# Rotary embedding of the Q/K projections: rotated in place in the projection banks (and the SBUF staging area for the last tile), with the bank-release waits re-based

A Trainium2 kernel in raw Bass, reviewed for correctness before it was run.

## The reference

~~~python
import numpy as np
import jax
import jax.numpy as jnp
def _softmax(x, axis=-1):
    return jax.nn.softmax(x, axis=axis)
def _gelu(x):
    return jax.nn.gelu(x, approximate=True)
def _silu(x):
    return jax.nn.silu(x)
def _sigmoid(x):
    return jax.nn.sigmoid(x)
def _layernorm(x, axis=-1, eps=1e-05):
    m = jnp.mean(x, axis=axis, keepdims=True)
    v = jnp.var(x, axis=axis, keepdims=True)
    return (x - m) / jnp.sqrt(v + eps)
def _scatter_add(tgt, idx, src, axis=0):
    return tgt.at[idx].add(src)
def _segment_sum(src, seg, n):
    return jax.ops.segment_sum(src, seg, n)
kernel_name = 'mk_decoder_preln_d1_seqx_r8_ddc3aa'
def setup_inputs(seed: int=0):
    np.random.seed(seed)
    _w = jnp.asarray
    def _rec_inputs():
        import jax
        import jax.numpy as jnp
        _rk = jax.random.key(seed)
        x = -7.109e-05 + 0.9999 * jax.random.normal(jax.random.fold_in(_rk, 1), (2, 256, 512), jnp.float32)
        _lenS = 256 - jax.random.randint(jax.random.fold_in(_rk, 7), (2,), 0, max(1, 256 // 4) + 1, jnp.int32)
        _lenS2 = 512 - jax.random.randint(jax.random.fold_in(_rk, 8), (2,), 0, max(1, 512 // 4) + 1, jnp.int32)
        _ctx_4096P = jax.random.normal(jax.random.fold_in(_rk, 11), (2, 16, 512), jnp.float32)
        _ctx_4096c = jax.random.dirichlet(jax.random.fold_in(_rk, 511), 0.3 * jnp.ones((16,), jnp.float32), (2, 512))
        _ctx_4096t = jnp.einsum('bsk,bkd->bsd', _ctx_4096c, _ctx_4096P)
        _ctx_4096t = _ctx_4096t * jax.lax.rsqrt(jnp.mean(jnp.square(_ctx_4096t)) + 1e-12) * 0.953939
        ctx_4096 = -2.6191e-05 + 0.999952 * (_ctx_4096t + 0.3 * jax.random.normal(jax.random.fold_in(_rk, 611), (2, 512, 512), jnp.float32))
        return (x, ctx_4096)
    x, ctx_4096 = _rec_inputs()
    def _L0_attn_setup():
        import jax, jax.numpy as jnp
        import numpy as np
        import math
        B, T, D_IN, D_OUT = (2, 256, 512, 512)
        N_HEADS, N_KV = (32, 8)
        HEAD_DIM = D_OUT // N_HEADS
        GROUP_SIZE = N_HEADS // N_KV
        ROPE_BASE = 500000.0
        CTX = 256
        def _rope_tables(head_dim, base, seq_len):
            inv_freq = 1.0 / base ** (jnp.arange(0, head_dim, 2, dtype=jnp.float32) / head_dim)
            t = jnp.arange(seq_len, dtype=jnp.float32)
            freqs = jnp.einsum('i,j->ij', t, inv_freq)
            return (jnp.cos(freqs), jnp.sin(freqs))
        def _apply_rope(x, cos, sin):
            x1, x2 = jnp.split(x, 2, axis=-1)
            c = cos[None, None]
            s = sin[None, None]
            return jnp.concatenate([x1 * c - x2 * s, x1 * s + x2 * c], axis=-1)
        key = jax.random.key(seed)
        ks = jax.random.split(key, 5)
        scale = 0.02
        return {'x': jax.random.normal(ks[0], (B, T, D_IN), dtype=jnp.float32), 'Wq': jax.random.normal(ks[1], (D_IN, D_OUT), dtype=jnp.float32) * scale, 'Wk': jax.random.normal(ks[2], (D_IN, N_KV * HEAD_DIM), dtype=jnp.float32) * scale, 'Wv': jax.random.normal(ks[3], (D_IN, N_KV * HEAD_DIM), dtype=jnp.float32) * scale, 'Wo': jax.random.normal(ks[4], (D_OUT, D_OUT), dtype=jnp.float32) * scale}
    _L0_attn_all = _L0_attn_setup()
    _L0_attn_in = {k: v for k, v in _L0_attn_all.items() if k in ('Wq', 'Wk', 'Wv', 'Wo')}
    del _L0_attn_all
    def _L0_xattn_setup():
        import jax, jax.numpy as jnp
        import numpy as np
        TEXT_DIM = 512
        FEATURE_DIM = 512
        def _xavier_uniform(key, shape):
            fan_in, fan_out = (shape[1], shape[0])
            limit = float(np.sqrt(6.0 / (fan_in + fan_out)))
            return jax.random.uniform(key, shape, jnp.float32, -limit, limit)
        key = jax.random.key(seed)
        k1, k2, k3, k4 = jax.random.split(key, 4)
        text = jax.random.normal(k1, (8, 256, TEXT_DIM), jnp.float32)
        features = jax.random.normal(k2, (8, 72, FEATURE_DIM), jnp.float32)
        Wq = _xavier_uniform(k3, (FEATURE_DIM, TEXT_DIM))
        bq = jnp.zeros((FEATURE_DIM,), jnp.float32)
        Wk = _xavier_uniform(k4, (FEATURE_DIM, FEATURE_DIM))
        bk = jnp.zeros((FEATURE_DIM,), jnp.float32)
        return {'text': text, 'features': features, 'Wq': Wq, 'bq': bq, 'Wk': Wk, 'bk': bk}
    _L0_xattn_all = _L0_xattn_setup()
    _L0_xattn_in = {k: v for k, v in _L0_xattn_all.items() if k in ('Wq', 'bq', 'Wk', 'bk')}
    del _L0_xattn_all
    def _L0_ffn_setup():
        import jax, jax.numpy as jnp
        import numpy as np
        EPS = 1e-05
        def _bitlinear(x, w):
            scale = jnp.mean(jnp.abs(w))
            q = jnp.round(jnp.clip(w / (scale + EPS), -1.0, 1.0))
            deq = q * scale
            return x @ deq.T
        key = jax.random.key(seed)
        k1, k2, k3, k4 = jax.random.split(key, 4)
        B, S, H, I = (4, 256, 512, 1376)
        return {'hidden_states': jax.random.normal(k1, (B, S, H), dtype=jnp.float32), 'w_gate': jax.random.normal(k2, (I, H), dtype=jnp.float32) * 0.02, 'w_up': jax.random.normal(k3, (I, H), dtype=jnp.float32) * 0.02, 'w_down': jax.random.normal(k4, (H, I), dtype=jnp.float32) * 0.02}
    _L0_ffn_all = _L0_ffn_setup()
    _L0_ffn_in = {k: v for k, v in _L0_ffn_all.items() if k in ('w_gate', 'w_up', 'w_down')}
    del _L0_ffn_all
    return {'x': x, 'ctx_4096': ctx_4096, 'L0_attn_Wq': _L0_attn_in['Wq'], 'L0_attn_Wk': _L0_attn_in['Wk'], 'L0_attn_Wv': _L0_attn_in['Wv'], 'L0_attn_Wo': _L0_attn_in['Wo'], 'L0_xattn_Wq': _L0_xattn_in['Wq'], 'L0_xattn_bq': _L0_xattn_in['bq'], 'L0_xattn_Wk': _L0_xattn_in['Wk'], 'L0_xattn_bk': _L0_xattn_in['bk'], 'L0_ffn_w_gate': _L0_ffn_in['w_gate'], 'L0_ffn_w_up': _L0_ffn_in['w_up'], 'L0_ffn_w_down': _L0_ffn_in['w_down']}
def reference(x, ctx_4096, L0_attn_Wq, L0_attn_Wk, L0_attn_Wv, L0_attn_Wo, L0_xattn_Wq, L0_xattn_bq, L0_xattn_Wk, L0_xattn_bk, L0_ffn_w_gate, L0_ffn_w_up, L0_ffn_w_down):
    import jax
    import jax.numpy as jnp
    def _L0_attn_ref(x, Wq, Wk, Wv, Wo):
        import jax, jax.numpy as jnp
        import numpy as np
        import math
        B, T, D_IN, D_OUT = (2, 256, 512, 512)
        N_HEADS, N_KV = (32, 8)
        HEAD_DIM = D_OUT // N_HEADS
        GROUP_SIZE = N_HEADS // N_KV
        ROPE_BASE = 500000.0
        CTX = 256
        def _rope_tables(head_dim, base, seq_len):
            inv_freq = 1.0 / base ** (jnp.arange(0, head_dim, 2, dtype=jnp.float32) / head_dim)
            t = jnp.arange(seq_len, dtype=jnp.float32)
            freqs = jnp.einsum('i,j->ij', t, inv_freq)
            return (jnp.cos(freqs), jnp.sin(freqs))
        def _apply_rope(x, cos, sin):
            x1, x2 = jnp.split(x, 2, axis=-1)
            c = cos[None, None]
            s = sin[None, None]
            return jnp.concatenate([x1 * c - x2 * s, x1 * s + x2 * c], axis=-1)
        b, t, _ = x.shape
        cos, sin = _rope_tables(HEAD_DIM, ROPE_BASE, t)
        q = (x @ Wq).reshape(b, t, N_HEADS, HEAD_DIM).transpose(0, 2, 1, 3)
        k = (x @ Wk).reshape(b, t, N_KV, HEAD_DIM).transpose(0, 2, 1, 3)
        v = (x @ Wv).reshape(b, t, N_KV, HEAD_DIM).transpose(0, 2, 1, 3)
        q = _apply_rope(q, cos, sin)
        k = _apply_rope(k, cos, sin)
        k_h = jnp.repeat(k, GROUP_SIZE, axis=1)
        v_h = jnp.repeat(v, GROUP_SIZE, axis=1)
        scores = jnp.einsum('bhqd,bhkd->bhqk', q, k_h) / math.sqrt(HEAD_DIM)
        causal = jnp.triu(jnp.ones((t, t), dtype=bool), k=1)
        scores = jnp.where(causal[None, None], jnp.finfo(scores.dtype).min, scores)
        attn = jax.nn.softmax(scores, axis=-1)
        ctx = jnp.einsum('bhqk,bhkd->bhqd', attn, v_h)
        ctx = ctx.transpose(0, 2, 1, 3).reshape(b, t, D_OUT)
        return ctx @ Wo
    def _L0_xattn_ref(text, features, Wq, bq, Wk, bk):
        import jax, jax.numpy as jnp
        import numpy as np
        TEXT_DIM = 512
        FEATURE_DIM = 512
        def _xavier_uniform(key, shape):
            fan_in, fan_out = (shape[1], shape[0])
            limit = float(np.sqrt(6.0 / (fan_in + fan_out)))
            return jax.random.uniform(key, shape, jnp.float32, -limit, limit)
        Q = jnp.einsum('btx,dx->btd', text, Wq) + bq
        K = jnp.einsum('bpx,dx->bpd', features, Wk) + bk
        scale = 1.0 / jnp.sqrt(jnp.asarray(K.shape[-1], K.dtype))
        scores = jnp.einsum('btd,bpd->btp', Q, K) * scale
        attn = jax.nn.softmax(scores, axis=-1)
        attended = jnp.einsum('btp,bpd->btd', attn, features)
        return attended
    def _L0_ffn_ref(hidden_states, w_gate, w_up, w_down):
        import jax, jax.numpy as jnp
        import numpy as np
        EPS = 1e-05
        def _bitlinear(x, w):
            scale = jnp.mean(jnp.abs(w))
            q = jnp.round(jnp.clip(w / (scale + EPS), -1.0, 1.0))
            deq = q * scale
            return x @ deq.T
        gate = _bitlinear(hidden_states, w_gate)
        up = _bitlinear(hidden_states, w_up)
        inter = gate * up
        out = _bitlinear(inter, w_down)
        return out
    x = x + _L0_attn_ref(_layernorm(x, axis=-1), L0_attn_Wq, L0_attn_Wk, L0_attn_Wv, L0_attn_Wo)
    x = x + _L0_xattn_ref(_layernorm(x, axis=-1), ctx_4096, L0_xattn_Wq, L0_xattn_bq, L0_xattn_Wk, L0_xattn_bk)
    x = x + _L0_ffn_ref(_layernorm(x, axis=-1), L0_ffn_w_gate, L0_ffn_w_up, L0_ffn_w_down)
    return x
_drawn_inputs = setup_inputs
def setup_inputs(seed=0):
    import zlib
    import numpy as np
    out = dict(_drawn_inputs(seed))
    spreads = {'L0_xattn_bq': (0.0, 0.417), 'L0_xattn_bk': (0.0, 0.8)}
    factors = {'L0_attn_Wq': 8.0, 'L0_attn_Wk': 8.0}
    for name, (base, spread) in spreads.items():
        noise = np.random.default_rng([zlib.crc32(name.encode()), seed]).standard_normal(out[name].shape)
        drawn = base * np.exp(spread * noise) if base else spread * noise
        out[name] = jnp.asarray(drawn.astype(out[name].dtype))
    for name, factor in factors.items():
        out[name] = (out[name] * factor).astype(out[name].dtype)
    return out
~~~

## The kernel before

This version passed the check below.

Parts that the change does not touch are left out, as marked.

~~~python
from contextlib import ExitStack
import numpy as np
import concourse.bass as bass
from concourse import mybir
F32 = mybir.dt.float32
F32R = mybir.dt.float32r
F16 = mybir.dt.float16
BF16 = mybir.dt.bfloat16
ALU = mybir.AluOpType
ACT = mybir.ActivationFunctionType
AX = mybir.AxisListType
P = 128
B, T, D = 2, 256, 512
TT = B * T // P
KD = D // P
HEADS, KV, DH = 32, 8, 16
GROUP = HEADS // KV
NG = B * KV
CTX = 512
PT = CTX // P
INNER = 1376
IT = 11
LAST = INNER - (IT - 1) * P
QK = (HEADS + KV) * DH
QKV = QK + KV * DH
WARM_UP = 4
MASKED = -1.0e30
LOWEST = -3.0e38
MAXIMA = 2 * GROUP
EPS = 1e-5
ROUND = 1.5 * 2.0 ** 23
INTER_SCALE = 1.0 / 16
def inner_rows(it):
    return P if it < IT - 1 else LAST
def decoder_layer(nc, x_d, ctx_d, ctxT_d, wqkv_d, wo_d, xwq_d, xwk_d, bq_d, bk_d,
                  gate_d, up_d, down_d, ident_d, mask_d, rope_d, out_d):
    stack = ExitStack()
    with stack:
        def sb(name, shape, dt=F32, where=stack):
            return where.enter_context(nc.sbuf_tensor(name, shape, dt))
# ... lines 41 to 45 left out
        def sem(name):
            return stack.enter_context(nc.semaphore(name))
# ... lines 48 to 148 left out
        ps = stack.enter_context(nc.psum_tensor("ps", [P, 8, D], F32))
        x_in = [sem(f"x_in{t}") for t in range(TT)]
        ident_in = sem("ident_in")
        wqkv_in = [sem(f"wqkv_in{k}") for k in range(KD)]
        const_in, xw_in, wo_in, raw_in = (
            sem("const_in"), sem("xw_in"), sem("wo_in"), sem("raw_in"))
        ctxT_in, ctx_in = [sem(f"ctxT_in{b}") for b in range(B)], [sem(f"ctx_in{b}") for b in range(B)]
        m_placed = [sem("m_placed0"), sem("m_placed1")]
        up_in = [sem(f"up_in{k}") for k in range(KD)]
        out_stored = sem("out_stored")
        consts_set, bkbc_set, stack_set = sem("consts_set"), sem("bkbc_set"), sem("stack_set")
        bkq_set = sem("bkq_set")
        dot_ready, c_ready, neground_set = sem("dot_ready"), sem("c_ready"), sem("neground_set")
        var_ready, rstd_ready, xn_ready = sem("var_ready"), sem("rstd_ready"), sem("xn_ready")
        shift_ready = sem("shift_ready")
        xnT_ps, xnT_sb, xnT_low = sem("xnT_ps"), sem("xnT_sb"), sem("xnT_low")
        w_high, w_low_done = sem("w_high"), sem("w_low_done")
        qkv_ps, rope_read, roped_ready, v_sb = (
            sem("qkv_ps"), sem("rope_read"), sem("roped_ready"), sem("v_sb"))
        hi_ready, lo_ready = sem("hi_ready"), sem("lo_ready")
        stT_ps, stT_act = sem("stT_ps"), sem("stT_act")
        side_full = [sem(f"side_full{s}") for s in range(4)]
        side_read = [sem(f"side_read{s}") for s in range(4)]
        column_ps, column_read = sem("column_ps"), sem("column_read")
        v_act = sem("v_act")
        split_hi, split_lo, evacuated_hi = sem("split_hi"), sem("split_lo"), sem("evacuated_hi")
        smax_ps, max_done, mT_ps, m_sb = sem("smax_ps"), sem("max_done"), sem("mT_ps"), sem("m_sb")
        sT_ps, exp_done, causal_done = sem("sT_ps"), sem("exp_done"), sem("causal_done")
        pv_ps, pv_sb, oT_ps, norm_done = sem("pv_ps"), sem("pv_sb"), sem("oT_ps"), sem("norm_done")
        abs_done, inv_ready, pool_whole, dve_whole, tern_ready = (
            sem("abs_done"), sem("inv_ready"), sem("pool_whole"), sem("dve_whole"), sem("tern_ready"))
        tot_ready, dve_step = sem("tot_ready"), sem("dve_step")
        xnb_ready, hT_hi = sem("xnb_ready"), sem("hT_hi")
        gate_ps, up_ps, gate_sb, inter_ready, in_hi_ready, in_lo_ready = (
# ... lines 183 to 187 left out
        TILE_BANK = (0, 5, 6, 0)
        ST_BANKS = (5, 1, 6, 2)
        def qkv_bank(t, e):
            return bank(((1, 2), (3, 4), (7, 4))[t][e])
        NST = 5
        def st_bank(s):
            return ST_BANKS[s % len(ST_BANKS)]
        def st_evacuated(eng, s):
            if s >= 2 * NST:
                wait_side_read(eng, "st", s)
                return
            eng.wait_ge(stT_act, s + 1)
        def st_target(s):
            t, n = divmod(s, NST)
            if n < KV // 2:
                return qsT[t // 2][:, 4 * n:4 * n + 4, (t % 2) * P:(t % 2 + 1) * P]
            return ksT[:, 0:4, t * P:(t + 1) * P]
        PAIRED = (0, 2, 1, 3, 4, 6, 5, 7)
# ... lines 206 to 216 left out
        CH = [0, 4, 8, 13]
        POOL_CHUNKS = [(0, 0), (0, 1), (0, 2), (1, 0), (1, 1), (1, 2), (1, 3), (2, 0)]
        DVE_CHUNKS = [(w, c) for w in range(3) for c in range(len(chunks(w))) if (w, c) not in POOL_CHUNKS]
# ... lines 220 to 226 left out
        BESIDE = [
# ... lines 228 to 251 left out
        AFTER = [("cc", 3), ("wo", 2), ("tern", 2, 3), ("tern", 2, 4), ("ffn", 0), ("n2", 2), ("wo", 3),
# ... lines 253 to 260 left out
        COLUMN_AT = {17: ("sum", 2), 11: ("sum", 1), 3: ("sum", 0), 13: ("dot",)}
        EARLY = 3
        ST_ON_ACT = (11, 12, 13, 14, 15, 16, 18)
        UP_LOADS, CTX_LOAD, DOWN_LOADS = {4: (0, 1), 5: (2, 3)}, 8, {11: (0,), 12: (1,), 13: (2, 3)}
        COLUMNS = sorted(COLUMN_AT)
# ... lines 266 to 272 left out
        SIDE_BANKS = (6, 7, 0, 1)
# ... lines 274 to 278 left out
                used[s] += 1
        maxima_read, bank0_used = {}, {}
        for it in range(NG + 1):
            for slot in range(3 if it < NG else 1):
                for piece in beside(it, slot):
                    in_bank0 = piece in BANK0
                    if in_bank0:
                        maxima_read[piece] = max(MAXIMA * it + (GROUP if slot else 0), 1)
                    take_banks([piece], (2 if in_bank0 else 0,))
                if slot == 0:
                    bank0_used[it] = used[2]
        take_banks(beside(NG, 1) + beside(NG, 2) + [p for it in range(NG + 1, NG + 4) for slot in range(3)
                                                    for p in beside(it, slot)], (2, 3, 0))
        take_banks(AFTER, (1, 0))
        proj_place = up_q[:, :, :].rearrange("p a b -> p (a b)").bitcast(F32)[:, 0:QK]
        def side_bank(*piece):
            return ps[:, SIDE_BANKS[side_at[piece][0]], :]
        def wait_side(eng, *piece):
            s, n = side_at[piece]
            eng.wait_ge(side_full[s], n + 1)
        def wait_side_read(eng, *piece):
            s, n = side_at[piece]
            eng.wait_ge(side_read[s], n + 1)
        split = {"wo": (wo, xwq_r, wo_r), "ctxT": (ctxT[1], ctxT1_hi, ctxT1_r), "ctx": (ctx_n[1], ctx1_hi, ctx_n1_r)}
        SPLITS = [p[1:] for p in [q for step in BESIDE for slot in step for q in slot] + AFTER if p[0] == "high"]
        EVACUATED = [p for p in [q for step in BESIDE for slot in step for q in slot] + AFTER
                     if p[0] == "a" or p[0:2] == ("xT", 1) or p in (("cc", 2), ("cc", 3), ("g", 1, 0), ("g", 1, 1), ("xpT", 2), ("xpT", 3))]
        def wait_split(eng, name):
            eng.wait_ge(split_lo, 1 + max(n for n, s in enumerate(SPLITS) if s[0] == name))
        def low_part(name):
            return split[name][2]
        def side_done(*piece):
            return side_read[side_at[piece][0]]
        def whole(eng, unit, w, c):
# ... lines 313 to 316 left out
            v = raw[0:rows, at:at + n]
            unit.tensor_scalar(v, v, inv[0:rows, w:w + 1], ROUND, ALU.mult, ALU.add
                               ).then_inc(pool_whole if unit is nc.gpsimd else dve_whole, 1)
        block = stack.enter_context(nc.Block())
        @block.sync
        def _(sp):
# ... lines 323 to 374 left out
            for t in range(TT):
                b, q = divmod(t, 2)
                sp.wait_ge(out_ready, t + 1)
                sp.dma_start(out_d[b, q * P:(q + 1) * P, :], x[:, t, :]).then_inc(out_stored, 16)
            sp.wait_ge(out_stored, 16 * TT)
        @block.gpsimd
        def _(pool):
            nc.gpsimd.memset(neghalf[:, :], -0.5).then_inc(consts_set, 1)
            nc.gpsimd.memset(ones[:, :], 1.0).then_inc(consts_set, 1)
            nc.gpsimd.memset(vaug[:, :, :, DH:2 * DH], 1.0).then_inc(consts_set, 1)
            pool.wait_ge(consts_set, 3)
            def root(n):
# ... lines 387 to 392 left out
            for s in range(2):
                nc.gpsimd.memset(stk[:, s, HEADS:HEADS + KV, 0, 0:1], -1.0).then_inc(stack_set, 1)
            root(0)
            def w_low(k):
# ... lines 397 to 412 left out
            pool.wait_ge(xw_in, 32)
            nc.gpsimd.tensor_scalar(bkq[:, :], xwq[:, 0, :], bqk[:, 1, 0:1], None, ALU.mult).then_inc(bkq_set, 1)
            for k in range(1, KD):
                nc.gpsimd.tensor_scalar(bkq_term, xwq[:, k, :], bqk[:, 1, k:k + 1], None, ALU.mult
                                        ).then_inc(bkq_set, 1)
                pool.wait_ge(bkq_set, 2 * k)
                nc.gpsimd.tensor_tensor(bkq[:, :], bkq[:, :], bkq_term, ALU.add).then_inc(bkq_set, 1)
                pool.wait_ge(bkq_set, 2 * k + 1)
            def side(pieces):
                for piece in pieces:
                    if piece[0] == "whole":
                        whole(pool, nc.gpsimd, *piece[1:])
                    if piece[0] in ("wo", "xo"):
                        root(norm_no(1 if piece[0] == "wo" else 2, piece[1]))
            for it in range(NG + 4):
                i = it - 2
                if 0 <= i < NG:
                    pool.wait_ge(exp_done, i + 1)
                    for first in (0, 4 * T):
                        width = T if first == 0 else P
                        v = prob[:, i % 2, first:first + GROUP * width].rearrange(
                            "p (h q) -> p h q", h=GROUP)[:, :, 0:P]
# ... lines 435 to 440 left out
        def _(act):
            act.dma_start(rope[:, :, :, :], rope_d).then_inc(const_in, 16)
            act.dma_start(maskf[:, P:2 * P], mask_d).then_inc(const_in, 16)
            act.dma_start(bqk[:, 0, :], bq_d).then_inc(const_in, 16)
            act.dma_start(bqk[:, 1, :], bk_d).then_inc(const_in, 16)
            def tile_T(t):
                act.wait_ge(xnT_ps, t + 1)
                nc.scalar.copy((xnT if t == 0 else xnT_r)[:, :, t * P:(t + 1) * P],
                               bank(TILE_BANK[t]).rearrange("p (k q) -> p k q", k=KD)).then_inc(xnT_sb, 1)
            def heads_high(t, e):
                act.wait_ge(roped_ready, 2 * t + e + 1)
                if t >= 2:
                    act.wait_ge(stT_ps, NST * (t - 1))
                else:
                    act.wait_ge(stack_set, 4)
                r = roped[:, t % 2, :].rearrange("p (h d) -> p h d", d=DH)
                s = stk[:, t % 2, :, :, :].bitcast(F32R)
                if e == 0:
                    nc.scalar.copy(s[:, 0:HEADS, 1:3, :],
                                   r[:, 0:HEADS, :].unsqueeze(2).broadcast_to([P, HEADS, 2, DH])
                                   ).then_inc(hi_ready, 1)
                else:
                    nc.scalar.copy(s[:, HEADS:, 1:4:2, :],
                                   r[:, HEADS:, :].unsqueeze(2).broadcast_to([P, KV, 2, DH])
                                   ).then_inc(hi_ready, 1)
            def stacks(lo, hi):
                for s in range(lo, hi):
                    act.wait_ge(stT_ps, s + 1)
                    nc.scalar.copy(st_target(s), bank(st_bank(s)).rearrange("p (a q) -> p a q", a=4)
                                   ).then_inc(stT_act, 1)
            def sum_abs(w, c):
                rows, at, n = chunks(w)[c]
                if w == 1:
                    act.wait_ge(up_in[c], 16)
                elif c == 0:
                    act.wait_ge(raw_in, 16 * (1 if w == 0 else 2 + KD))
                if w == 1 and c == 0:
                    act.wait_ge(rope_read, 2 * TT)
                nc.scalar.activation(tern_target(w)[0:rows, at:at + n], raw[0:rows, at:at + n], ACT.Abs,
                                     accum_out=part[0:rows, w, c:c + 1]).then_inc(abs_done, 1)
            def ternary(w, c):
                rows, at, n = chunks(w)[c]
                wait_whole(act, w, c)
                act.wait_ge(abs_done, CH[w + 1])
                act.wait_ge(neground_set, 1)
                nc.scalar.activation(tern_target(w)[0:rows, at:at + n], raw[0:rows, at:at + n], ACT.Sign,
                                     bias=neground[0:rows, :]).then_inc(tern_ready, 1)
            def xattn_prob(t):
                act.wait_ge(xnb_ready, t + 1)
                if t >= 2:
                    wait_side(act, "xpT", t - 2)
                nc.scalar.activation(xprob[:, t % 2, :], side_bank("xs", t), ACT.Exp, bias=xnb[:, t:t + 1],
                                     scale=D ** -0.5, accum_out=xsum[:, t:t + 1]).then_inc(side_done("xs", t), 1)
# ... lines 494 to 506 left out
            def side(pieces):
                for piece in pieces:
                    kind, arg = piece[0], piece[1:]
                    if kind == "high":
# ... lines 511 to 515 left out
                        else:
                            act.wait_ge(ctxT_in[1] if name == "ctxT" else ctx_in[1], 16)
                        nc.scalar.copy(split[name][1][:, k, :], split[name][0][:, k, :]).then_inc(split_hi, 1)
                    if kind in ("a", "cc", "g", "xpT"):
                        wait_side(act, *piece)
                    if kind == "pq":
                        wait_side(act, *piece)
                        nc.scalar.copy(proj_place[:, 0:D], side_bank(*piece)).then_inc(side_done(*piece), 1)
                    elif kind == "pk":
                        wait_side(act, *piece)
                        nc.scalar.copy(vaug[:, arg[0], :, 0:DH], side_bank(*piece)[:, KV * DH:2 * KV * DH].rearrange(
                            "p (h d) -> p h d", h=KV)).then_inc(v_act, 1)
                        nc.scalar.copy(proj_place[:, D:QK], side_bank(*piece)[:, 0:KV * DH]
                                       ).then_inc(side_done(*piece), 1)
# ... lines 530 to 543 left out
                    elif piece in EVACUATED:
# ... lines 545 to 559 left out
                        else:
                            for j in range(2):
                                m = 2 * arg[1] + j
                                ins = nc.scalar.activation(gT1_hi[:, m, :], side_bank(*piece)[:, j * T:(j + 1) * T],
                                                           ACT.Identity, bias=cvec[:, m:m + 1])
                        ins.then_inc(evacuated_hi, 1)
                    elif kind == "cc":
                        nc.scalar.copy(ctx_cols[:, :, arg[0] % 2 * P:(arg[0] % 2 + 1) * P],
                                       side_bank(*piece).rearrange("p (k q) -> p k q", k=KD)
                                       ).then_inc(side_done(*piece), 1)
                    elif kind == "xT":
                        layer, t = arg
                        wait_side(act, *piece)
                        src = side_bank(*piece).rearrange("p (k q) -> p k q", k=KD)
                        nc.scalar.copy(h_hi[:, :, t * P:(t + 1) * P], src).then_inc(hT_hi, 1)
                    elif kind == "g":
                        b, half = arg
                        for j in range(2):
                            m = 2 * half + j
                            ins = nc.scalar.activation(gT0[:, m, :],
                                                       side_bank(*piece)[:, j * T:(j + 1) * T],
                                                       ACT.Identity, bias=cvec[:, m:m + 1])
                        ins.then_inc(side_done(*piece), 1)
                    elif kind == "xs":
                        xattn_prob(arg[0])
# ... lines 585 to 643 left out
        def _(dve):
            steps = [0]
            def link(ins):
                steps[0] += 1
                ins.then_inc(dve_step, 1)
                dve.wait_ge(dve_step, steps[0])
            def tile_of(n):
                return n if n < TT else 2 * ((n - TT) // 4) + n % 2
            def stats(n):
                s = n % 2
                link(nc.vector.bn_stats(stat[:, s, :], x[:, tile_of(n), :]))
                link(nc.vector.bn_aggr(mv[:, s, :], stat[:, s, :]))
                if n >= 2:
                    dve.wait_ge(rstd_ready, n - 1)
                nc.vector.tensor_scalar(veps[:, s:s + 1], mv[:, s, 1:2], EPS, None, ALU.add).then_inc(var_ready, 1)
            def normalise(n, transposed):
                s = n % 2
                dve.wait_ge(rstd_ready, n + 1)
                transposed()
                nc.vector.tensor_scalar(xn[:, s, :], x[:, tile_of(n), :], mv[:, s, 0:1], rstd[:, s:s + 1],
                                        ALU.subtract, ALU.mult).then_inc(xn_ready, 1)
            def rotate(t, e):
                lo, hi = (0, HEADS) if e == 0 else (HEADS, HEADS + KV)
                nh = hi - lo
                if t < EARLY:
                    dve.wait_ge(qkv_ps, 2 * t + e + 1)
                    src = qkv_bank(t, e)
                else:
                    name = ("pq" if e == 0 else "pk", t)
                    wait_side_read(dve, *name)
                    src = proj_place[:, lo * DH:hi * DH]
                if t >= 2:
                    dve.wait_ge(hi_ready, 2 * (t - 2) + e + 1)
                to = roped[:, t % 2, lo * DH:hi * DH]
                tmp = rope_tmp[:, lo * DH:hi * DH]
                halves = src[:, 0:nh * DH].rearrange("p (h e d) -> p h e d", e=2, d=DH // 2)
                cos = rope[:, t % 2, 0, :].unsqueeze(1).broadcast_to([P, nh, DH])
                nc.vector.tensor_tensor(to.rearrange("p (h d) -> p h d", d=DH),
                                        src[:, 0:nh * DH].rearrange("p (h d) -> p h d", d=DH), cos, ALU.mult)
                if e == 1 and t < EARLY:
                    nc.vector.tensor_copy(vaug[:, t, :, 0:DH], src[:, nh * DH:nh * DH + KV * DH].rearrange(
                        "p (h d) -> p h d", h=KV)).then_inc(v_sb, 1)
                for half in range(2):
                    sin = rope[:, t % 2, 1, half * 8:half * 8 + 8].unsqueeze(1).broadcast_to([P, nh, DH // 2])
                    ins = nc.vector.tensor_tensor(tmp.rearrange("p (h e d) -> p h e d", e=2, d=DH // 2)[:, :, half, :],
                                                  halves[:, :, 1 - half, :], sin, ALU.mult)
                ins.then_inc(rope_read, 1)
                dve.wait_ge(rope_read, 2 * t + e + 1)
                nc.vector.tensor_tensor(to, to, tmp, ALU.add).then_inc(roped_ready, 1)
            def heads_low(t, e):
                dve.wait_ge(hi_ready, 2 * t + e + 1)
                r = roped[:, t % 2, :].rearrange("p (h d) -> p h d", d=DH)
                s = stk[:, t % 2, :, :, :]
                w = s.bitcast(F32R)
                if e == 0:
                    nc.vector.tensor_tensor(w[:, 0:HEADS, 3, :], r[:, 0:HEADS, :], s[:, 0:HEADS, 1, :],
                                            ALU.subtract).then_inc(lo_ready, 1)
                else:
                    nc.vector.tensor_tensor(w[:, HEADS:, 2, :], r[:, HEADS:, :], s[:, HEADS:, 1, :],
                                            ALU.subtract).then_inc(lo_ready, 1)
            def tile_low(t):
                dve.wait_ge(xnT_sb, t + 1)
                nc.vector.tensor_tensor(xnT_lo[:, :, (t - 1) * P:t * P],
                                        bank(TILE_BANK[t]).rearrange("p (k q) -> p k q", k=KD),
                                        xnT_r[:, :, t * P:(t + 1) * P].bitcast(F32), ALU.subtract
                                        ).then_inc(xnT_low, 1)
            def mean_shift(t):
                dve.wait_ge(rstd_ready, t + 1)
                if t == 3:
                    dve.wait_ge(xn_ready, 2)
                nc.vector.tensor_scalar(shift[:, t % 2:t % 2 + 1], mv[:, t % 2, 0:1], rstd[:, t % 2:t % 2 + 1], -1.0,
                                        ALU.mult, ALU.mult).then_inc(shift_ready, 1)
            link(nc.vector.memset(part[:, :, :], 0.0))
            for t in range(TT):
                dve.wait_ge(x_in[t], 16)
                stats(t)
# ... lines 720 to 737 left out
            nc.vector.tensor_tensor_reduce(stat[:, 0, 0:KD], bqk[:, 0, :], bqk[:, 1, :], 1.0, 0.0,
                                           ALU.mult, ALU.add, dotp[:, :]).then_inc(dot_ready, 1)
            rotate(2, 0)
            rotate(2, 1)
# ... lines 742 to 744 left out
            def scale_of(w):
                nc.vector.tensor_scalar(scl[:, w:w + 1], column(), 1.0 / (D * INNER), None,
                                        ALU.mult).then_inc(column_read, 1)
                dve.wait_ge(column_read, column_no(("sum", w)))
                link(nc.vector.tensor_scalar(tot[:, w:w + 1], scl[:, w:w + 1], EPS, None, ALU.add))
                nc.vector.reciprocal(inv[:, w:w + 1], tot[:, w:w + 1]).then_inc(inv_ready, 1)
            def sum_parts(w):
                dve.wait_ge(abs_done, CH[w + 1])
                nc.vector.tensor_reduce(tot[:, w:w + 1], part[:, w, :], AX.X, ALU.add).then_inc(tot_ready, 1)
            def add_self(t):
                wait_side(dve, "wo", t)
# ... lines 756 to 759 left out
            def before(layer, t):
                n = norm_no(layer, t) - 2
                if n >= TT:
                    wait_side(dve, "xT", 1 + (n - TT) % 4 // 2, tile_of(n))
                else:
                    dve.wait_ge(xnT_ps, n + 1)
# ... lines 766 to 773 left out
            def x_bias(t):
# ... lines 775 to 778 left out
                link(nc.vector.tensor_tensor(xnb[:, c], xr[:, c], xmx[:, c], ALU.subtract))
                nc.vector.tensor_scalar(xnb[:, c], xnb[:, c], D ** -0.5, None, ALU.mult).then_inc(xnb_ready, 1)
            def add_cross(t):
                wait_side_read(dve, "xs", t)
# ... lines 783 to 795 left out
            def ffn(n):
                if n < B * IT:
# ... lines 798 to 803 left out
                    nc.vector.tensor_tensor(inter[0:r, n % 2, :], gate_s[0:r, n % 2, :], ps[0:r, 2 + n % 2, 0:T],
                                            ALU.mult).then_inc(inter_ready, 1)
                    dve.wait_ge(in_hi_ready, n + 1)
                    nc.vector.tensor_tensor(in_lo[0:r, n % 3, :], inter[0:r, n % 2, :], in_hi[0:r, n % 3, :],
# ... lines 808 to 816 left out
            def low_parts(piece):
# ... lines 818 to 840 left out
                else:
                    ins = nc.vector.tensor_tensor(xprobT_lo[:, arg[0] % 2, :, :],
                                                  side_bank(*piece).rearrange("p (k q) -> p k q", k=PT),
                                                  xprobT_hi[:, arg[0] % 2, :, :].bitcast(F32), ALU.subtract)
                ins.then_inc(side_done(*piece), 1)
            def row_max(scores, mask, to):
                nc.vector.tensor_tensor_reduce(scores, scores, mask, 1.0, LOWEST, ALU.add, ALU.max, to
                                               ).then_inc(max_done, 1)
# ... lines 849 to 858 left out
            def side(pieces):
                for piece in pieces:
# ... lines 861 to 878 left out
                    elif kind == "c":
                        wait_side(dve, *piece)
                        row = rope_tmp[:, 0:KD * 32].rearrange("p (k r) -> p k r", k=KD)
                        nc.vector.tensor_tensor(row, side_bank(*piece)[:, 0:KD * 32].rearrange("p (k r) -> p k r", k=KD),
                                                fold[:, :].unsqueeze(1).broadcast_to([P, KD, 32]),
                                                ALU.mult).then_inc(side_done(*piece), 1)
                        wait_side_read(dve, *piece)
                        nc.vector.tensor_reduce(cvec[:, 0:KD], row, AX.X, ALU.add).then_inc(c_ready, 1)
                    elif kind == "part":
                        sum_parts(*arg)
# ... lines 889 to 905 left out
            for it in range(NG + 4):
# ... lines 907 to 913 left out
                if 0 <= i < NG:
# ... lines 915 to 918 left out
                    for q in range(2):
                        nc.vector.tensor_tensor(
                            ctx_tok[b][:, q, 4 * DH * g:4 * DH * (g + 1)].rearrange("p (h d) -> p h d", d=DH),
                            o[:, q, :, 0:DH],
                            rden[:, i % 2, q, :].unsqueeze(2).broadcast_to([P, GROUP, DH]),
                            ALU.mult).then_inc(norm_done, 1)
                if it in COLUMN_AT:
                    take_column(COLUMN_AT[it])
# ... lines 927 to 942 left out
        def _(pe):
            def transpose_tile(to, src):
                for k in range(KD):
                    mm = nc.tensor.transpose(to[:, k * P:(k + 1) * P], src[:, k * P:(k + 1) * P], ident[:, :])
# ... lines 947 to 952 left out
            HEAD_COLS = (slice(0, D), slice(D, QKV))
# ... lines 954 to 974 left out
            def project(out, t, e):
                project_high(out, t, e)
                return project_low(out, t, e)
            def stack_T(to, s):
                t = s // NST
                for a in range(4):
                    h = 8 * (s - NST * t) + 2 * a
                    mm = nc.tensor.transpose(to[:, a * P:(a + 1) * P],
                                             stk[:, t % 2, h:h + 2, :, :].rearrange("p h c d -> p (h c d)"),
                                             ident[:, :])
                return mm
            def stacks(t):
                for s in range(NST * t, NST * t + NST):
                    if s in (0, 2):
                        pe.wait_ge(xnT_low, 1 + s // 2)
                    if s in (1, 3):
                        pe.wait_ge(rope_read, 2)
                        pe.wait_ge(v_sb, 1)
                    pe.wait_ge(lo_ready, 2 * t + 1 + (s % NST) // (NST - 1))
                    if s >= len(ST_BANKS):
                        st_evacuated(pe, s - len(ST_BANKS))
                    stack_T(bank(st_bank(s)), s).then_inc(stT_ps, 1)
            def three_passes(to, left, left_lo, right, right_lo):
                for k in range(KD):
                    for n, (lhs, rhs) in enumerate(((left, right), (left, right_lo), (left_lo, right))):
                        mm = nc.tensor.matmul(to, lhs(k), rhs(k), start=(k == 0 and n == 0),
                                              stop=(k == KD - 1 and n == 2))
                return mm
            def side_products(pieces):
                for piece in pieces:
                    kind, arg = piece[0], piece[1:]
                    if piece in side_at:
                        s, n = side_at[piece]
                        to = side_bank(*piece)
                        if n >= 1:
                            pe.wait_ge(side_read[s], n)
# ... lines 1011 to 1014 left out
                    if kind == "pq":
                        pe.wait_ge(xnT_sb, arg[0] + 1)
                        mm = project(to, arg[0], 0)
                    elif kind == "pk":
                        mm = project(to[:, 0:QKV - D], arg[0], 1)
                    elif kind == "st":
                        n = arg[0]
                        pe.wait_ge(lo_ready, 2 * (n // NST) + 1 + (n % NST) // (NST - 1))
                        mm = stack_T(to, n)
                    elif kind == "a":
                        m, half = arg
                        for k in range(KD):
                            mm = nc.tensor.matmul(to[:, 0:T], xwq[:, k, m * P:(m + 1) * P],
# ... lines 1028 to 1041 left out
                    elif kind == "cc":
                        t = arg[0]
                        pe.wait_ge(norm_done, 2 * KV * (t // 2 + 1))
                        mm = transpose_tile(to, ctx_tok[t // 2][:, t % 2, :])
                    elif kind == "wo":
# ... lines 1047 to 1075 left out
                    elif kind == "xs":
# ... lines 1077 to 1079 left out
                        wait_side_read(pe, "g", b, 1)
                        pe.wait_ge(ctxT_in[b], 16 if b else 16 * KD)
                        cols = slice(t % 2 * P, (t % 2 + 1) * P)
                        if b == 1:
# ... lines 1084 to 1093 left out
                    elif kind == "xo":
                        t = arg[0]
                        wait_side_read(pe, "xpT", t)
                        pe.wait_ge(ctx_in[t // 2], 16 if t >= 2 else 16 * PT)
                        if t >= 2:
                            wait_split(pe, "ctx")
# ... lines 1100 to 1137 left out
            def ffn_down(n):
# ... lines 1139 to 1145 left out
                for q in range(2):
                    for half in (in_hi, in_lo):
                        mm = nc.tensor.matmul(bank(4 + q), half[0:r, n % 3, q * P:(q + 1) * P],
                                              down_q[0:r, it * D:(it + 1) * D],
                                              start=(it == 0 and half is in_hi),
                                              stop=(it == IT - 1 and half is in_lo))
                    mm.then_inc(down_ps, 1)
            pe.wait_ge(consts_set, 2)
            for _ in range(WARM_UP):
                nc.tensor.matmul(bank(7), ones[:, :], ones[:, :].unsqueeze(1).broadcast_to([P, 4, P]),
                                 start=True, stop=True)
            pe.wait_ge(ident_in, 16)
            tile_T(0)
            pe.wait_ge(xnT_sb, 1)
            project_first(qkv_bank(0, 0), 0).then_inc(qkv_ps, 1)
            tile_T(1)
            project_first(qkv_bank(0, 1)[:, 0:QKV - D], 1).then_inc(qkv_ps, 1)
            project_high(qkv_bank(1, 0), 1, 0)
            tile_T(2)
            project_high(qkv_bank(1, 1)[:, 0:QKV - D], 1, 1)
            project_low(qkv_bank(1, 0), 1, 0).then_inc(qkv_ps, 1)
            project_low(qkv_bank(1, 1)[:, 0:QKV - D], 1, 1).then_inc(qkv_ps, 1)
            tile_T(3)
            stacks(0)
            project(qkv_bank(2, 0), 2, 0).then_inc(qkv_ps, 1)
            stacks(1)
            pe.wait_ge(rope_read, 4)
            pe.wait_ge(v_sb, 2)
            project(qkv_bank(2, 1)[:, 0:QKV - D], 2, 1).then_inc(qkv_ps, 1)
            def may_score_by_query(i):
                if i == 0:
                    pe.wait_ge(xnT_low, TT - 1)
                    pe.wait_ge(rope_read, 2)
                    pe.wait_ge(v_sb, 1)
                if i == KV:
                    pe.wait_ge(v_act, TT - EARLY)
                    for s in range(2 * NST, 4 * NST):
                        st_evacuated(pe, s)
                if i >= 1:
                    pe.wait_ge(max_done, MAXIMA * i)
                if bank0_used[i] >= 1:
                    pe.wait_ge(side_read[2], bank0_used[i])
            def early_queries(i, heads):
                b, g, gp, base = group(i)
                rows = slice(base, base + 64)
                for h in heads:
                    nc.tensor.matmul(ps[:, 0, h * P:(h + 1) * P], qsT[b][rows, 4 * gp + h, 0:P],
                                     ksT[rows, gp, b * T:b * T + P], start=True, stop=True).then_inc(smax_ps, 1)
            def late_queries(i, heads):
                b, g, gp, base = group(i)
                rows = slice(base, base + 64)
                for h in heads:
                    if h == 2 and i >= 1:
                        pe.wait_ge(m_sb, i)
                        if i in COLUMN_AT:
# ... lines 1201 to 1204 left out
            def maxima_T(i):
                pe.wait_ge(max_done, MAXIMA * (i + 1))
                nc.tensor.transpose(ps[0:2 * GROUP, 2, 0:P], mx[:, i % 2, :, :].rearrange("p q h -> p (q h)"),
                                    ident[:, :]).then_inc(mT_ps, 1)
            def column_sum(piece):
                if piece[0] == "dot":
                    pe.wait_ge(dot_ready, 1)
                    terms = dotp[:, :]
                else:
                    pe.wait_ge(tot_ready, piece[1] + 1)
                    terms = tot[:, piece[1]:piece[1] + 1]
                nc.tensor.matmul(column(), ones[:, :], terms, start=True, stop=True).then_inc(column_ps, 1)
            def may_score_by_key(i):
                pe.wait_ge(m_placed[i % 2], 32 * (i // 2 + 1))
                if i == 0:
                    pe.wait_ge(rope_read, 2 * EARLY)
                    pe.wait_ge(v_sb, EARLY)
                else:
                    pe.wait_ge(exp_done, i)
            def early_keys(i, n):
                b, g, gp, base = group(i)
                rows = slice(base, base + 64)
                nc.tensor.matmul(bank(3 + n), ksT[rows, gp, b * T:b * T + P],
                                 qsT[b][rows, 4 * gp + 2 * n:4 * gp + 2 * n + 2, :], start=True, stop=True)
            def late_keys(i):
                b, g, gp, base = group(i)
                rows = slice(base, base + 64)
                nc.tensor.matmul(bank(5), ksT[rows, gp, b * T + P:(b + 1) * T],
                                 qsT[b][rows, 4 * gp:4 * gp + 4, P:T],
                                 start=True, stop=True).then_inc(sT_ps, 1)
            def scores(i, j):
# ... lines 1236 to 1298 left out
def kernel(**inputs):
# ... lines 1300 to 1321 left out
    args = [nc.dram_tensor(k, v.shape, F32, kind="ExternalInput").ap() for k, v in arrays.items()]
    out = nc.dram_tensor("out_dram", (B, T, D), F32, kind="ExternalOutput").ap()
# ... lines 1324 to 1327 left out
~~~

## The change

The rotation used to write its result to a separate SBUF buffer, `roped`, which the high/low split then read. Now each projection is rotated where it lies: in its PSUM bank for the first three token tiles, and in `proj_place` for the fourth. ScalarE and VectorE read the split's input from there through `rotated(t, e)`. Because a bank stays live until the low part is taken, the waits that released a bank on `rope_read` now use `lo_ready`, and a new semaphore `turned` orders the in-place multiply before the add.

~~~diff
--- before.py
+++ after.py
@@ -162,10 +162,10 @@
         var_ready, rstd_ready, xn_ready = sem("var_ready"), sem("rstd_ready"), sem("xn_ready")
         shift_ready = sem("shift_ready")
         xnT_ps, xnT_sb, xnT_low = sem("xnT_ps"), sem("xnT_sb"), sem("xnT_low")
         w_high, w_low_done = sem("w_high"), sem("w_low_done")
-        qkv_ps, rope_read, roped_ready, v_sb = (
-            sem("qkv_ps"), sem("rope_read"), sem("roped_ready"), sem("v_sb"))
+        qkv_ps, turned, roped_ready, v_sb = (
+            sem("qkv_ps"), sem("turned"), sem("roped_ready"), sem("v_sb"))
         hi_ready, lo_ready = sem("hi_ready"), sem("lo_ready")
         stT_ps, stT_act = sem("stT_ps"), sem("stT_act")
         side_full = [sem(f"side_full{s}") for s in range(4)]
         side_read = [sem(f"side_read{s}") for s in range(4)]
@@ -290,8 +290,12 @@
         take_banks(beside(NG, 1) + beside(NG, 2) + [p for it in range(NG + 1, NG + 4) for slot in range(3)
                                                     for p in beside(it, slot)], (2, 3, 0))
         take_banks(AFTER, (1, 0))
         proj_place = up_q[:, :, :].rearrange("p a b -> p (a b)").bitcast(F32)[:, 0:QK]
+        def rotated(t, e):
+            columns = slice(0, D) if e == 0 else slice(D, QK)
+            place = proj_place[:, columns] if t >= EARLY else qkv_bank(t, e)[:, 0:QK - D if e else D]
+            return place.rearrange("p (h d) -> p h d", d=DH)
         def side_bank(*piece):
             return ps[:, SIDE_BANKS[side_at[piece][0]], :]
         def wait_side(eng, *piece):
             s, n = side_at[piece]
@@ -452,17 +456,17 @@
                 if t >= 2:
                     act.wait_ge(stT_ps, NST * (t - 1))
                 else:
                     act.wait_ge(stack_set, 4)
-                r = roped[:, t % 2, :].rearrange("p (h d) -> p h d", d=DH)
+                r = rotated(t, e)
                 s = stk[:, t % 2, :, :, :].bitcast(F32R)
                 if e == 0:
                     nc.scalar.copy(s[:, 0:HEADS, 1:3, :],
-                                   r[:, 0:HEADS, :].unsqueeze(2).broadcast_to([P, HEADS, 2, DH])
+                                   r.unsqueeze(2).broadcast_to([P, HEADS, 2, DH])
                                    ).then_inc(hi_ready, 1)
                 else:
                     nc.scalar.copy(s[:, HEADS:, 1:4:2, :],
-                                   r[:, HEADS:, :].unsqueeze(2).broadcast_to([P, KV, 2, DH])
+                                   r.unsqueeze(2).broadcast_to([P, KV, 2, DH])
                                    ).then_inc(hi_ready, 1)
             def stacks(lo, hi):
                 for s in range(lo, hi):
                     act.wait_ge(stT_ps, s + 1)
@@ -474,9 +478,9 @@
                     act.wait_ge(up_in[c], 16)
                 elif c == 0:
                     act.wait_ge(raw_in, 16 * (1 if w == 0 else 2 + KD))
                 if w == 1 and c == 0:
-                    act.wait_ge(rope_read, 2 * TT)
+                    act.wait_ge(lo_ready, 2 * TT)
                 nc.scalar.activation(tern_target(w)[0:rows, at:at + n], raw[0:rows, at:at + n], ACT.Abs,
                                      accum_out=part[0:rows, w, c:c + 1]).then_inc(abs_done, 1)
             def ternary(w, c):
                 rows, at, n = chunks(w)[c]
@@ -671,36 +675,33 @@
                 else:
                     name = ("pq" if e == 0 else "pk", t)
                     wait_side_read(dve, *name)
                     src = proj_place[:, lo * DH:hi * DH]
-                if t >= 2:
-                    dve.wait_ge(hi_ready, 2 * (t - 2) + e + 1)
-                to = roped[:, t % 2, lo * DH:hi * DH]
+                src = src[:, 0:nh * DH]
                 tmp = rope_tmp[:, lo * DH:hi * DH]
-                halves = src[:, 0:nh * DH].rearrange("p (h e d) -> p h e d", e=2, d=DH // 2)
+                halves = src.rearrange("p (h e d) -> p h e d", e=2, d=DH // 2)
                 cos = rope[:, t % 2, 0, :].unsqueeze(1).broadcast_to([P, nh, DH])
-                nc.vector.tensor_tensor(to.rearrange("p (h d) -> p h d", d=DH),
-                                        src[:, 0:nh * DH].rearrange("p (h d) -> p h d", d=DH), cos, ALU.mult)
-                if e == 1 and t < EARLY:
-                    nc.vector.tensor_copy(vaug[:, t, :, 0:DH], src[:, nh * DH:nh * DH + KV * DH].rearrange(
-                        "p (h d) -> p h d", h=KV)).then_inc(v_sb, 1)
                 for half in range(2):
                     sin = rope[:, t % 2, 1, half * 8:half * 8 + 8].unsqueeze(1).broadcast_to([P, nh, DH // 2])
-                    ins = nc.vector.tensor_tensor(tmp.rearrange("p (h e d) -> p h e d", e=2, d=DH // 2)[:, :, half, :],
-                                                  halves[:, :, 1 - half, :], sin, ALU.mult)
-                ins.then_inc(rope_read, 1)
-                dve.wait_ge(rope_read, 2 * t + e + 1)
-                nc.vector.tensor_tensor(to, to, tmp, ALU.add).then_inc(roped_ready, 1)
+                    nc.vector.tensor_tensor(tmp.rearrange("p (h e d) -> p h e d", e=2, d=DH // 2)[:, :, half, :],
+                                            halves[:, :, 1 - half, :], sin, ALU.mult)
+                heads = src.rearrange("p (h d) -> p h d", d=DH)
+                nc.vector.tensor_tensor(heads, heads, cos, ALU.mult).then_inc(turned, 1)
+                if e == 1 and t < EARLY:
+                    nc.vector.tensor_copy(vaug[:, t, :, 0:DH], qkv_bank(t, e)[:, nh * DH:nh * DH + KV * DH].rearrange(
+                        "p (h d) -> p h d", h=KV)).then_inc(v_sb, 1)
+                dve.wait_ge(turned, 2 * t + e + 1)
+                nc.vector.tensor_tensor(src, src, tmp, ALU.add).then_inc(roped_ready, 1)
             def heads_low(t, e):
                 dve.wait_ge(hi_ready, 2 * t + e + 1)
-                r = roped[:, t % 2, :].rearrange("p (h d) -> p h d", d=DH)
+                r = rotated(t, e)
                 s = stk[:, t % 2, :, :, :]
                 w = s.bitcast(F32R)
                 if e == 0:
-                    nc.vector.tensor_tensor(w[:, 0:HEADS, 3, :], r[:, 0:HEADS, :], s[:, 0:HEADS, 1, :],
+                    nc.vector.tensor_tensor(w[:, 0:HEADS, 3, :], r, s[:, 0:HEADS, 1, :],
                                             ALU.subtract).then_inc(lo_ready, 1)
                 else:
-                    nc.vector.tensor_tensor(w[:, HEADS:, 2, :], r[:, HEADS:, :], s[:, HEADS:, 1, :],
+                    nc.vector.tensor_tensor(w[:, HEADS:, 2, :], r, s[:, HEADS:, 1, :],
                                             ALU.subtract).then_inc(lo_ready, 1)
             def tile_low(t):
                 dve.wait_ge(xnT_sb, t + 1)
                 nc.vector.tensor_tensor(xnT_lo[:, :, (t - 1) * P:t * P],
@@ -987,11 +988,10 @@
                 for s in range(NST * t, NST * t + NST):
                     if s in (0, 2):
                         pe.wait_ge(xnT_low, 1 + s // 2)
                     if s in (1, 3):
-                        pe.wait_ge(rope_read, 2)
                         pe.wait_ge(v_sb, 1)
-                    pe.wait_ge(lo_ready, 2 * t + 1 + (s % NST) // (NST - 1))
+                    pe.wait_ge(lo_ready, 2 if s == 3 else 2 * t + 1 + (s % NST) // (NST - 1))
                     if s >= len(ST_BANKS):
                         st_evacuated(pe, s - len(ST_BANKS))
                     stack_T(bank(st_bank(s)), s).then_inc(stT_ps, 1)
             def three_passes(to, left, left_lo, right, right_lo):
@@ -1168,15 +1168,15 @@
             tile_T(3)
             stacks(0)
             project(qkv_bank(2, 0), 2, 0).then_inc(qkv_ps, 1)
             stacks(1)
-            pe.wait_ge(rope_read, 4)
+            pe.wait_ge(lo_ready, 4)
             pe.wait_ge(v_sb, 2)
             project(qkv_bank(2, 1)[:, 0:QKV - D], 2, 1).then_inc(qkv_ps, 1)
             def may_score_by_query(i):
                 if i == 0:
                     pe.wait_ge(xnT_low, TT - 1)
-                    pe.wait_ge(rope_read, 2)
+                    pe.wait_ge(lo_ready, 2)
                     pe.wait_ge(v_sb, 1)
                 if i == KV:
                     pe.wait_ge(v_act, TT - EARLY)
                     for s in range(2 * NST, 4 * NST):
@@ -1216,9 +1216,9 @@
                 nc.tensor.matmul(column(), ones[:, :], terms, start=True, stop=True).then_inc(column_ps, 1)
             def may_score_by_key(i):
                 pe.wait_ge(m_placed[i % 2], 32 * (i // 2 + 1))
                 if i == 0:
-                    pe.wait_ge(rope_read, 2 * EARLY)
+                    pe.wait_ge(lo_ready, 2 * EARLY)
                     pe.wait_ge(v_sb, EARLY)
                 else:
                     pe.wait_ge(exp_done, i)
             def early_keys(i, n):
~~~

## The check

The check is the build for the chip, then a run in the instruction-level simulator with its race detector on. The run must end, and the outputs must be finite and agree with the reference within bounds. The ways it can end:

A. it passes
B. a data race: two accesses to the same memory (SBUF, PSUM or DRAM) that nothing orders, a PSUM bank conflict among them
C. a semaphore race: a wait that different increments can meet, or an increment or clear that is not ordered with a wait and can change what the wait sees
D. deadlock or hang: instructions wait on each other for ever, whether the build finds the cycle, the simulator stops, or the run times out
E. NaN or inf turns up in an output or on the way
F. wrong values: finite, but they differ from the reference by more than the check allows
G. a read of memory that was never written or still holds another tile's data, or an access out of bounds
H. the build refuses the kernel: no space, an operand or instruction that the hardware rules do not allow, or a check of the builder such as low-precision accumulation
I. the chip stops the program with an error

## The review, before the run

**Order inside `rotate`.** The two sine products read `halves` into `tmp` before `heads` is overwritten, so the pair-swap sees unrotated data. The final add reads what the cosine multiply wrote. It is held by `dve.wait_ge(turned, 2 * t + e + 1)`, with one increment per call. VectorE completes in order, so that wait also covers both `tmp` writes.

The cosine multiply overwrites `src` with no wait after the sine products read it. This is a write after read on one strict-FIFO engine. The Trainium skill's VectorE page (DVE Perf Modes) warns about same-engine read-after-write, which is not this case. It is still the one new unsynchronised pair.

`rope_tmp` reuse: the `turned` wait of the intervening `rotate` call follows the previous add, so that read is over.

**Banks.** `qkv_bank` gives 1,2 / 3,4 / 7,4. Each now lives until `heads_low`. `heads_low` waits `hi_ready`, and `heads_high` waits `roped_ready`, so `lo_ready` covers every reader.
- Bank 1, retaken by stack s=1: `lo_ready` >= 1 means (0,0) is finished. Safe.
- Bank 2, retaken by s=3: the old formula gives 1, which would be too low. The new `2 if s == 3` gives 2, and `v_sb` 1 covers the V copy. Safe.
- Bank 4, retaken by `project(2,1)`: `lo_ready` 4 and `v_sb` 2. s=9 already waited for 2+1+1 = 4, so no new dependency.
- Banks 3, 4 and 5 in the by-key scores: `may_score_by_key(0)` waits `lo_ready` 6 and `v_sb` 3.
- Bank 7: main-loop side pieces take only slots 0, 2 and 3 (banks 6, 0 and 1), and slot 1 comes with `AFTER`. PV work for group 0 needs its by-key scores first. Safe.

**ACT against DVE on one bank.** `heads_high(t,e)` starts after the add. For e=1 the V copy precedes the add in the queue. DVE returns to that bank only after `hi_ready`. Meanwhile `rotate` works on another bank, and its second use of bank 4 follows `lo_ready` 4. No collision found.

**`proj_place`, t=3.** ACT writes it, and `wait_side_read` orders the rotation. The two column ranges, 0:512 and 512:640, are disjoint. The next writer is `sum_abs(1, 0)`, which now waits `lo_ready` 8, after both split reads.

**Deadlock.** Three waits became later.
- s=3 needs `heads_high(0,1)` and `heads_low(0,1)` ahead of its evacuation. s=4 already needs `lo_ready` 2, so a cycle requires ACT to evacuate s=3 before that `heads_high`.
- `may_score_by_key(0)` already waits for the placed maxima of group 0. `rotate(2, ·)` is in VectorE's prologue, and `heads_low(2, ·)` most likely follows it directly.
- `sum_abs(1,0)` needs `heads_high(3,1)` earlier on ACT. Up-weights load at steps 4 and 5, their column sum is taken at step 11, and tile 3's stacks must be evacuated by step 8. That order is plausible, but the schedule is not shown.

**Semaphores.** `turned`, `roped_ready`, `hi_ready` and `lo_ready` each reach 8 and each has one producing engine. No surviving `rope_read` use is visible.

**Operand rules.** Each VectorE instruction has at most one PSUM input. PSUM writes are fp32. `row_max` already writes PSUM in place. `rotated` slices to 512 or 128 columns and yields [P,32,16] or [P,8,16], matching the broadcasts. No matmul accumulates onto a rotated bank: projections restart with their own groups and the stacks are transposes.

**Removed wait.** The `hi_ready` wait in `rotate` protected only the two-slot `roped`, which `rotate` no longer writes. `stk` reuse is still guarded by `stT_ps >= NST * (t - 1)`.

**Numerics.** Same products and same fp32 add, only reordered in time. No unwritten columns are read.

**Least trust:** the unsynchronised in-place multiply in `rotate`, then the later `lo_ready` waits against the hidden ACT order.

A 81%, B 8%, C 1%, D 6%, E 0.5%, F 1%, G 1%, H 1%, I 0.5%

Forecast: A.

## The result

The version failed with a data race.

~~~text
RaceCondition: Single-core race (core 0)
WRITE(ps) without proper synchronization with prior op READ(ps) which is DVE instruction #18, but this WRITE is only synchronized with DVE instructions through #15.
Prior Instruction I-844 : DVE TensorTensor wait:S[qkv_ps]>=1 out=[dt.float32@rope_tmp_set:[[640, 128], [16, 32], [1, 8]]] in=[dt.float32@ps_set+520:[[4096, 128], [16, 32], [1, 8]], dt.float32@rope_set+16:[[64, 128], [0, 32], [1, 8]]] op=AluOpType.mult 
Current Instruction I-846 : DVE TensorTensor out=[dt.float32@ps_set+512:[[4096, 128], [1, 512]]] in=[dt.float32@ps_set+512:[[4096, 128], [1, 512]], dt.float32@rope_set:[[64, 128], [0, 32], [1, 16]]] op=AluOpType.mult  update:S[turned]++1
~~~

## The repair

A later version passed the same check. Against the failing version:

~~~diff
--- before.py
+++ after.py
@@ -676,26 +676,28 @@
                     name = ("pq" if e == 0 else "pk", t)
                     wait_side_read(dve, *name)
                     src = proj_place[:, lo * DH:hi * DH]
                 src = src[:, 0:nh * DH]
                 tmp = rope_tmp[:, lo * DH:hi * DH]
                 halves = src.rearrange("p (h e d) -> p h e d", e=2, d=DH // 2)
                 cos = rope[:, t % 2, 0, :].unsqueeze(1).broadcast_to([P, nh, DH])
                 for half in range(2):
                     sin = rope[:, t % 2, 1, half * 8:half * 8 + 8].unsqueeze(1).broadcast_to([P, nh, DH // 2])
-                    nc.vector.tensor_tensor(tmp.rearrange("p (h e d) -> p h e d", e=2, d=DH // 2)[:, :, half, :],
-                                            halves[:, :, 1 - half, :], sin, ALU.mult)
+                    ins = nc.vector.tensor_tensor(tmp.rearrange("p (h e d) -> p h e d", e=2, d=DH // 2)[:, :, half, :],
+                                                  halves[:, :, 1 - half, :], sin, ALU.mult)
+                ins.then_inc(turned, 1)
+                dve.wait_ge(turned, 4 * t + 2 * e + 1)
                 heads = src.rearrange("p (h d) -> p h d", d=DH)
                 nc.vector.tensor_tensor(heads, heads, cos, ALU.mult).then_inc(turned, 1)
                 if e == 1 and t < EARLY:
                     nc.vector.tensor_copy(vaug[:, t, :, 0:DH], qkv_bank(t, e)[:, nh * DH:nh * DH + KV * DH].rearrange(
                         "p (h d) -> p h d", h=KV)).then_inc(v_sb, 1)
-                dve.wait_ge(turned, 2 * t + e + 1)
+                dve.wait_ge(turned, 4 * t + 2 * e + 2)
                 nc.vector.tensor_tensor(src, src, tmp, ALU.add).then_inc(roped_ready, 1)
             def heads_low(t, e):
                 dve.wait_ge(hi_ready, 2 * t + e + 1)
                 r = rotated(t, e)
                 s = stk[:, t % 2, :, :, :]
                 w = s.bitcast(F32R)
                 if e == 0:
                     nc.vector.tensor_tensor(w[:, 0:HEADS, 3, :], r, s[:, 0:HEADS, 1, :],
                                             ALU.subtract).then_inc(lo_ready, 1)
~~~

## Which parts matter

Each of these was run through the same check:

- only the part of the repair at lines 685 to 686 (from `nc.vector.tensor_tensor(tmp.rearrange("p (h e d) -> p h e d", e=2, d=D`) of the failing version: failed with a data race ("RaceCondition: Single-core race (core 0) / READ(ps) without proper synchronization with prior op WRITE(ps) which is DVE instruction #20, but this READ is only synchronized with DVE instructions through #19. / Prior Instruction I-847 : DVE TensorTensor wait:S[turned]>=1 out=[dt.float32@ps_set+512:[[4096, 128], [1, 512]]] in=[dt.float32@ps_set+512:[[4096, 128], [1, 512]], dt.float32@rope_set:[[64, 128], [0, 32], [1, 16]]] op=AluOpType.mult  update:S[turned]++1")
- only the part of the repair at lines 692 to 692 (from `dve.wait_ge(turned, 2 * t + e + 1)`) of the failing version: failed with a data race, as before

## Why

**The fault.** In `rotate` the two sine products read the projection and write `tmp`. The next instruction overwrites that projection, with nothing in between:

`nc.vector.tensor_tensor(heads, heads, cos, ALU.mult).then_inc(turned, 1)`

The wait on that increment, `dve.wait_ge(turned, 2 * t + e + 1)`, comes after it in program order. That wait orders the final add behind the multiply. It does nothing for the multiply against the two reads before it.

**Reading the message.**
- The input offset 520 is bank 1 (512 columns per bank) plus 8. `qkv_bank(0, 0)` is bank 1, so this is t=0, e=0.
- Plus 8 is `halves[:, :, 1 - half, :]` with `half` = 0. I-844 is therefore the first sine product, DVE #18.
- I-846 reads and writes `ps_set+512`, 512 columns wide, with `rope_set` at offset 0 as the table. That is the in-place cosine multiply.
- I-846 prints no wait. The checker counts it as ordered only after DVE instructions through #15, so the read by #18 is unordered with the write.

The second sine product reads the other half of each head from the same bank. It is equally unordered, although the message names only the first. The same code runs for every `(t, e)`. For t=3 the in-place target is `proj_place` in SBUF. The run stopped at the first report, so the later trips are not shown.

**Why the older version passed.** There the cosine product went to `roped`, so nothing in `rotate` wrote the memory the sine products read. Its wait on `rope_read` stood before the only in-place instruction, `tensor_tensor(to, to, tmp, ALU.add)`. Rotating in place created a second ordering need, and the change kept one wait per call on VectorE's own work.

**The repair.** It has two edits, and both are needed.

1. The last sine product now carries `ins.then_inc(turned, 1)`, followed by `dve.wait_ge(turned, 4 * t + 2 * e + 1)`. This orders the multiply after both reads. One increment on the later product is enough for the check: with this edit alone, the next report says synchronisation reaches #19, one past #18.
2. The final wait becomes `4 * t + 2 * e + 2`. Each call now gives two increments. With calls numbered c = 2t + e, the sine increment brings `turned` to 2c + 1 and the cosine increment to 2c + 2. Eight calls end at 16.

The part runs bear this out. With only the first edit, the final wait at t=0, e=0 is still `turned` >= 1, and the sine increment already meets it. The add can then read `src` before the cosine multiply (#20) has written it. The report names exactly that write, with synchronisation only through #19.

With only the second edit, the multiply is still unordered and the check fails with a data race as before. In that form the first call would also wait for 2 with a single increment behind it. That follows from the count; no run shown reached it.

The repair adds real completion waits, so it orders the accesses and does not merely quiet the check. Nothing in it is unrelated.

**What had no part in it.** The repaired version leaves `rotated(t, e)` and all the `lo_ready` waits as they were, and passes. What DVE #15 is, and why synchronisation stood there, is not shown.

## On a chip

Not settled by anything shown: the Trainium skill's VectorE page (DVE Perf Modes) reports stale data for an unwaited same-engine read after write, whereas this is a write after read, which it does not measure. Its picture of an operation issuing after the previous one has consumed its last input makes harm here less likely, but it also says an instruction that is not held starts earlier. The race left by the first half of the repair is a read after write, the kind that page did measure.

## The review in hindsight

The review found the exact pair and then let it go: "The cosine multiply overwrites `src` with no wait after the sine products read it. This is a write after read on one strict-FIFO engine." It called the pair unsynchronised, yet its forecast of A treated FIFO issue as probably sufficient for the check. The skill passage it cited is a warning about read-after-write and grants nothing to the reverse case. The chance for B stayed at 8%.

Its own text shows the inconsistency. For `rope_tmp`, also a DVE read followed by a DVE write, it looked for a semaphore and found one: "the `turned` wait of the intervening `rotate` call follows the previous add". Held to the same standard, `src` has no such wait. Laying out the three instructions with their waits shows this before any run: two reads, a write of the same columns, and only then the wait.

"Least trust" named the right place, and the checks on banks, `lo_ready` and deadlock agree with the repaired version's pass.

## What to carry to other kernels

When a result is moved onto its own input, list every earlier instruction that reads that memory and find the completed wait or the explicit drain that separates each one from the new write. Instructions on one engine count too: here the race detector rejected a same-engine write after read that had only program order behind it. When an increment is added to a counting semaphore, recompute every wait on it, because an old threshold can be met by the new increment, as the run with only the first half of the repair showed.
